# A change to a kernel

A Trainium2 kernel in raw Bass. Each change is traced through the code before it is run; then its result is given, and at the end why.

## The inputs

From the reference program:

~~~python
kernel_name = 'mk_prb_d1_jaxref_r4_10e0ce'
~~~

The reference program's inputs, by name, type and shape:

~~~text
L0_attn_x: float32 [2, 2048, 256]
L0_attn_W_in: float32 [256, 1024]
L0_attn_conv_w: float32 [512, 4]
L0_attn_conv_b: float32 [512]
L0_attn_W_x: float32 [512, 96]
L0_attn_W_dt: float32 [64, 512]
L0_attn_b_dt: float32 [512]
L0_attn_A_log: float32 [512, 16]
L0_attn_D: float32 [512]
L0_attn_W_out: float32 [512, 256]
L0_ffn_ln1_g: float32 [256]
L0_ffn_ln1_b: float32 [256]
L0_ffn_ln2_g: float32 [256]
L0_ffn_ln2_b: float32 [256]
L0_ffn_wq: float32 [256, 256]
L0_ffn_bq: float32 [256]
L0_ffn_wk: float32 [256, 256]
L0_ffn_bk: float32 [256]
L0_ffn_wv: float32 [256, 256]
L0_ffn_bv: float32 [256]
L0_ffn_wo: float32 [256, 256]
L0_ffn_bo: float32 [256]
L0_ffn_gate_w: float32 [256, 8]
L0_ffn_gate_b: float32 [8]
L0_ffn_w1: float32 [8, 256, 1024]
L0_ffn_b1: float32 [8, 1024]
L0_ffn_w2: float32 [8, 1024, 256]
L0_ffn_b2: float32 [8, 256]
~~~

## The kernel

This version passes the check below. Parts that the changes do not touch are left out, as marked.

~~~python
from contextlib import ExitStack
import concourse.bass as bass
from concourse import mybir
ALU = mybir.AluOpType
ACT = mybir.ActivationFunctionType
AX = mybir.AxisListType
F32 = mybir.dt.float32
BF16 = mybir.dt.bfloat16
I32 = mybir.dt.int32
ds = bass.ds
P = 128
BANK = 512
EPS = 1e-5
HEADS = 16
HD = 16
GH = 4
VW = HD + 1
STACK = 6 * HD
Q_PARTS = [0, 0, 1, 0, 2, 1]
K_PARTS = [0, 1, 0, 2, 0, 1]
MT = 256
class Place:
    def __init__(self, nc, ctx, phase):
        self.nc, self.ctx, self.phase = nc, ctx, phase
    def sb(self, name, shape, dt=F32):
        return self.ctx.enter_context(self.nc.sbuf_tensor(f"{self.phase}_{name}", shape, dt))
    def ps(self, name, shape, dt=F32):
        return self.ctx.enter_context(self.nc.psum_tensor(f"{self.phase}_{name}", shape, dt))
    def sem(self, name):
        return self.ctx.enter_context(self.nc.semaphore(f"{self.phase}_{name}"))
class Chain:
    def __init__(self, eng, sem):
        self.eng, self.sem, self.base, self.n = eng, sem, 0, 0
    def at(self, base):
        self.base, self.n = base, 0
    def step(self, ins):
        self.n += 1
        ins.then_inc(self.sem, 1)
        self.eng.wait_ge(self.sem, self.base + self.n)
# ... lines 40 to 46 left out
def make_identity(pool, ident, sem):
    pool.memset(ident[:, :], 0.0).then_inc(sem, 1)
    pool.wait_ge(sem, 1)
    pool.affine_select(out=ident[:, :], in_=ident[:, :], compare_op=ALU.not_equal, fill=1.0,
                       base=0, pattern=[[-1, P]], channel_multiplier=1).then_inc(sem, 1)
def rstd_steps(dve, chain, var, root, r, tmp, var_ready, root_ready, n):
    dve.wait_ge(root_ready, n)
    dve.wait_ge(var_ready, n)
    chain.step(dve.reciprocal(r, root))
    chain.step(dve.tensor_tensor(tmp, r, r, ALU.mult))
    chain.step(dve.tensor_tensor(tmp, tmp, var, ALU.mult))
    chain.step(dve.tensor_scalar(tmp, tmp, -0.5, 1.5, ALU.mult, ALU.add))
    chain.step(dve.tensor_tensor(r, r, tmp, ALU.mult))
def phase_project(nc, x, g1, b1, wq, bq, wk, bk, wv, bv, xn_d, xnT_d, parts_d, v_d, batches):
    T, C = x.shape
    KC = C // P
    TG = BANK // P
    NB = T // batches // BANK
    GB = HEADS // GH
    assert NB % 2 == 0
    with ExitStack() as ctx:
        m = Place(nc, ctx, "proj")
        X = [m.sb(f"x{s}", [P, TG, C]) for s in range(2)]
        HN = [m.sb(f"hn{s}", [P, TG, C]) for s in range(2)]
        ST = m.sb("stats", [P, TG, 6])
        MV = m.sb("meanvar", [P, TG, 2])
        V, ROOT, R, TMP = (m.sb(n, [P, TG]) for n in ("var", "root", "rstd", "tmp"))
# ... lines 74 to 76 left out
        WQK = m.sb("wqk", [P, 2, KC, C])
# ... lines 78 to 80 left out
        ONE = m.sb("one", [1, P])
        ident = m.sb("ident", [P, P])
# ... lines 83 to 85 left out
        VS = [m.sb(f"vs{n}", [P, HEADS, VW]) for n in range(2)]
        pT = [m.ps(f"pT{n}", [P, BANK]) for n in range(4)]
        pQ = [m.ps(f"pQ{n}", [P, BANK]) for n in range(2)]
        pV = [m.ps(f"pV{n}", [P, BANK]) for n in range(2)]
        w_in = m.sem("w_in")
        id_ready = m.sem("id_ready")
# ... lines 92 to 127 left out
        with nc.Block() as block:
            @block.gpsimd
            def _(pool):
                make_identity(pool, ident, id_ready)
                def load_x(c, s):
                    pool.dma_start(X[s][:, :, :], x[ds(c * BANK, BANK), :].rearrange("(t p) c -> p t c", p=P)
# ... lines 134 to 147 left out
                def body(c, u, s, b, cb, left):
                    if left >= 1:
                        scale(c + 1, 1 - s)
                    if left >= 2:
# ... lines 152 to 156 left out
            def _(sp):
# ... lines 158 to 165 left out
                def store_xn(c, u, s):
                    sp.wait_ge(xn_done, c * TG + TG)
                    sp.dma_start(xn_d[ds(c * BANK, BANK), :].rearrange("(t p) c -> p t c", p=P),
                                 X[s][:, :, :]).then_inc(xn_out[s], 16)
                store_xn(0, 0, 0)
                def body(c, u, s, b, cb, left):
                    sp.wait_ge(turned_sb[0], c * KC + 2 * KC)
                    sp.sem_inc(waited_sp, 1)
                    sp.dma_start(xnT_d[:, ds(c * BANK, BANK)].rearrange("(k p) t -> p k t", p=P),
                                 TR[s][0][:, :, :]).then_inc(xnT_out[s], 16)
                    if left >= 1:
                        store_xn(c + 1, u + s, 1 - s)
                    for r in range(4):
                        qk, k = divmod(r, KC)
                        sp.wait_ge(qk_low, c * 4 + (r + 1))
                        sp.sem_inc(waited_sp, 1)
# ... lines 182 to 184 left out
                    for t in range(TG):
                        sp.wait_ge(v_sb, c * TG + (t + 3))
                        sp.dma_start(v_d[ds(b * GB, GB), ds(cb * BANK + t * P, P), :]
                                     .rearrange("g t x -> t g x"), VS[t % 2][:, :, :]
# ... lines 189 to 197 left out
            def _(pe):
                for s in range(2):
                    pe.sem_inc(rows_used[s], 1)
                pe.wait_ge(w_in, 16 * 8)
                pe.wait_ge(id_ready, 2)
                pe.wait_ge(ones_ready, 3)
                def body(c, u, s, b, cb, left):
                    for n in range(2):
# ... lines 206 to 209 left out
                        for k in range(KC):
                            pe.wait_ge(turned_sb[n], c * KC + (k + 1))
                            for t in range(TG):
                                mm = pe.transpose(pT[2 * n + k][:, t * P:(t + 1) * P],
                                                  (X, HN)[n][s][:, t, k * P:(k + 1) * P], ident[:, :])
                            mm.then_inc(turned[n], 1)
                    pe.wait_ge(turned_sb[1], c * KC + 2 * KC)
                    pe.sem_inc(rows_used[s], 1)
                    for r in range(4):
                        qk, k = divmod(r, KC)
                        pe.wait_ge(qk_hi, c * 4 + (r + 1))
                        for kk in range(KC):
                            mm = pe.matmul(pQ[r % 2][:, :], WQK[:, qk, kk, k * P:(k + 1) * P],
                                           TR[s][1][:, kk, :], start=(kk == 0), stop=(kk == KC - 1))
                        mm.then_inc(qk_ps, 1)
# ... lines 225 to 233 left out
            def _(act):
                act.sem_inc(turned_sb[0], KC)
                act.sem_inc(qk_hi, 2)
                act.sem_inc(v_sb, 2)
                for s in range(2):
                    act.sem_inc(xnT_out[s], 16)
                    act.sem_inc(parts_out[s], 16)
                    act.sem_inc(v_out[s], 16)
# ... lines 242 to 248 left out
                def body(c, u, s, b, cb, left):
                    act.wait_ge(xnT_out[s], u * 16 + 16)
                    for k in range(KC):
                        act.wait_ge(turned[0], c * KC + (k + 1))
                        act.copy(TR[s][0][:, k, :], pT[k][:, :]).then_inc(turned_sb[0], 1)
                    for r in range(4):
                        qk, k = divmod(r, KC)
                        if r % 2 == 0 and left >= 1:
                            root(c + 1, r // 2)
                        act.wait_ge(qk_ps, c * 4 + (r + 1))
                        act.wait_ge(qk_r, c * 4 + (r + 1))
                        act.activation(QF[r % 2][:, :], pQ[r % 2][:, :], ACT.Identity,
                                       bias=BQK[:, qk, k:k + 1]).then_inc(qk_f, 1)
                        act.wait_ge(parts_out[r % 2], c * 32 + (16 * (r // 2) + 16))
                        act.activation(QP[r % 2][:, 0, :], pQ[r % 2][:, :], ACT.Identity,
                                       bias=BQK[:, qk, k:k + 1]).then_inc(qk_hi, 1)
                    for t in range(TG):
                        act.wait_ge(v_ps, c * TG + (t + 1))
                        act.wait_ge(v_out[t % 2], c * 32 + (16 * (t // 2) + 16))
                        act.copy(VS[t % 2][:, :, 0:HD],
                                 pV[t % 2][:, 0:C].rearrange("p (h d) -> p h d", d=HD)).then_inc(v_sb, 1)
                chunks(act, body)
            @block.vector
            def _(dve):
                dve.sem_inc(turned_sb[1], KC)
                dve.sem_inc(qk_r, 2)
                dve.memset(ONE[:, :], 1.0).then_inc(ones_ready, 1)
                for n in range(2):
                    dve.memset(VS[n][:, :, HD:VW], 1.0).then_inc(ones_ready, 1)
                chain = Chain(dve, norm_s)
                def variance(c, s, n):
                    for t in range(TG):
                        chain.mark(dve.bn_stats(ST[:, t, :], X[s][:, t, :]))
                    chain.join()
                    dve.sem_inc(waited_v, 1)
                    for t in range(TG):
                        chain.mark(dve.bn_aggr(MV[:, t, :], ST[:, t, :]))
                    chain.join()
                    dve.tensor_scalar(V[:, :], MV[:, :, 1], EPS, None, ALU.add).then_inc(var_ready, 1)
                def normalise(c, s, n):
                    rstd_steps(dve, chain, V[:, :], ROOT[:, :], R[:, :], TMP[:, :],
                               var_ready, root_ready, c * 2 + (n + 1))
                    for t in range(TG):
                        ins = dve.tensor_scalar((X, HN)[n][s][:, t, :], X[s][:, t, :], MV[:, t, 0:1],
                                                R[:, t:t + 1], ALU.subtract, ALU.mult)
                        if n == 0:
                            ins.then_inc(xn_done, 1)
                    if n == 1:
                        ins.then_inc(hn_raw, 1)
                def norm(c, u, s, part):
                    if part == 0:
                        dve.wait_ge(x_in[s], u * 16 + 16)
                        variance(c, s, 0)
                    if part == 1:
                        normalise(c, s, 0)
                        dve.wait_ge(xn_done, c * TG + TG)
                        variance(c, s, 1)
                    if part == 2:
                        dve.wait_ge(rows_used[s], u + 1)
                        normalise(c, s, 1)
                for part in range(3):
                    norm(0, 0, 0, part)
                PER = chain.n
                def body(c, u, s, b, cb, left):
                    chain.at(c * PER + PER)
                    if left >= 1:
                        norm(c + 1, u + s, 1 - s, 0)
                    for k in range(KC):
                        dve.wait_ge(turned[1], c * KC + (k + 1))
                        dve.tensor_copy(TR[s][1][:, k, :], pT[2 + k][:, :]).then_inc(turned_sb[1], 1)
                    for r in range(4):
                        n = r % 2
                        if n == 0 and left >= 1:
                            norm(c + 1, u + s, 1 - s, r // 2 + 1)
                        dve.wait_ge(qk_f, c * 4 + (r + 1))
                        dve.wait_ge(qk_hi, c * 4 + (r + 3))
                        dve.tensor_tensor(QR[n][:, :], QF[n][:, :], QP[n][:, 0, :], ALU.subtract
                                          ).then_inc(qk_r, 1)
                        dve.wait_ge(qk_r, c * 4 + (r + 3))
                        dve.tensor_copy(QP[n][:, 1, :], QR[n][:, :]).then_inc(qk_mid, 1)
                        dve.wait_ge(qk_mid, c * 4 + (r + 1))
                        dve.tensor_tensor(QP[n][:, 2, :], QR[n][:, :], QP[n][:, 1, :], ALU.subtract
                                          ).then_inc(qk_low, 1)
                chunks(dve, body)
def phase_attention(nc, parts_d, v_d, oraw_d, slots_d, batches):
    L = parts_d.shape[3]
    QC = L // BANK
    KT = L // P
    QT = BANK // P
    GC = GH * HD
# ... lines 339 to 344 stand in the diff
    LOADS = 13
    SLOTS, ZR = slots_d.shape[0], 16 * P
    assert RING % QC == 0 and NI % RING == 0 and SM_KT * KT == NSM
    with ExitStack() as ctx:
        m = Place(nc, ctx, "attn")
        KS = [m.sb(f"ks{s}", [P, GH, L], BF16) for s in range(RING)]
        QS = [m.sb(f"qs{s}", [P, GH, BANK], BF16) for s in range(RING)]
        VS = [m.sb(f"vs{s}", [P, KT, GH, VW]) for s in range(RING)]
        PR = [m.sb(f"pr{n}", [P, 2, BANK]) for n in range(4)]
        OE = [m.sb(f"oe{n}", [P, BANK]) for n in range(2)]
# ... lines 355 to 388 stand in the diff
            return i * (RING // QC) + s // QC, s % QC, s, i
        def bodies(eng, body):
            if NI > RING:
                with eng.Fori(0, NI // RING - 1) as i:
                    for s in range(RING):
                        body(i, s, 9)
            for s in range(RING):
                body(NI // RING - 1, s, RING - 1 - s)
        with nc.Block() as block:
            @block.sync
            def _(sp):
                def load(i, s):
                    g, qc, slot, _ = where(i, s)
                    for a in range(6):
                        rows = slice(a * HD, (a + 1) * HD)
                        sp.dma_start(QS[slot][rows, :, :],
                                     parts_d[0, Q_PARTS[a]][ds(g * GC, GC), qc * BANK:(qc + 1) * BANK]
                                     .rearrange("(h c) t -> c h t", c=HD)).then_inc(ops_in[slot], 16)
                        sp.dma_start(KS[slot][rows, :, :],
                                     parts_d[1, K_PARTS[a]][ds(g * GC, GC), :]
                                     .rearrange("(h c) t -> c h t", c=HD)).then_inc(ops_in[slot], 16)
                    sp.dma_start(VS[slot][:, :, :, :],
                                 v_d[ds(g, 1), :, :].rearrange("g (k p) x -> p (g k) x", p=P)
# ... lines 412 to 422 stand in the diff
                    load(0, s)
                max_rows(0, 0)
                sp.wait_ge(zeroed, 1)
                for r in range(0, SLOTS, ZR):
                    k = min(ZR, SLOTS - r) // P
                    sp.dma_start(slots_d[r:r + k * P, :].rearrange("(t p) c -> p t c", p=P),
                                 ZERO[:, :].unsqueeze(1).to_broadcast([P, k, slots_d.shape[1]])
                                 ).then_inc(slots_out, 16)
                def body(i, s, left):
                    if left >= 3:
                        sp.wait_ge(pv_done, i * (RING * KT) + (s * KT + 2))
                        load(i, s + 3)
                    if left >= 1:
                        max_rows(i, s + 1)
                    sp.wait_ge(o_sb, i * RING + (s + 3))
                    sp.dma_start(oraw_d[ds(i * RING + s, 1), :, :].rearrange("i p q -> p (i q)"),
                                 OE[s % 2][:, :]).then_inc(o_out[s % 2], 16)
                bodies(sp, body)
                sp.wait_ge(slots_out, 16 * -(-SLOTS // ZR))
                for n in range(2):
# ... lines 443 to 450 stand in the diff
            @block.tensor
            def _(pe):
                def scores_max(i, s, n0, n1):
                    _, _, slot, use = where(i, s)
                    for n in range(n0, n1):
                        head, rest = divmod(n, QT * QC)
# ... lines 457 to 474 stand in the diff
                        mm = pe.matmul(pS[pair][:, h, :],
                                       KS[slot][0:STACK_M, 2 * pair + h, kt * P:(kt + 1) * P],
                                       QS[slot][0:STACK_M, 2 * pair + h, :], start=True, stop=True)
# ... lines 478 to 493 stand in the diff
                scores(0, 0, 0, 1)
                def body(i, s, left):
                    for kt in range(KT):
                        n = kt * SM_KT
                        ahead = [(i, s, kt + 1)] if kt + 1 < KT else [(i, s + 1, 0)] if left >= 1 else []
                        for pair in range(2):
                            if ahead:
                                scores(*ahead[0], pair)
                            if left >= 2:
                                scores_max(i, s + 2, n + pair * SM_KT // 4, n + (pair + 1) * SM_KT // 4)
# ... lines 504 to 511 stand in the diff
                def copy_out(i, s):
# ... lines 513 to 519 stand in the diff
                    for kt in range(KT):
                        act.wait_ge(pv_done, i * (RING * KT) + (s * KT + kt + 1))
                        for pair in range(2):
                            act.wait_ge(s_ps, i * (RING * 2 * KT) + (s * 2 * KT + kt * 2 + pair + 1))
                            act.activation(PR[2 * (kt % 2) + pair][:, :, :], pS[pair][:, :, :], ACT.Exp,
                                           scale=HD ** -0.5).then_inc(p_sb, 1)
                        if kt == 0:
                            copy_out(i, s)
                bodies(act, body)
                copy_out(NI // RING - 1, RING)
# ... lines 530 to 550 stand in the diff
                    chain.step(dve.tensor_tensor(MR[:, :], MN[:, :], MS[:, 0, :], ALU.subtract))
# ... lines 552 to 559 stand in the diff
                maxima(0, 1, 0, NSM)
# ... lines 561 to 572 stand in the diff
    DI = w_out.shape[0]
    N = a_log.shape[1] // (DI // P)
    R = w_dt.shape[0]
    KC, JT = C // P, DI // P
    NCH = T // BANK
    CB = NCH // batches
    QN = 4
    NQ = N // QN
    TG = BANK // P
    TAPS = conv_w.shape[1] // JT
    NPS = 2 * JT + 1 + JT
    assert NCH % 2 == 0 and CB % 2 == 0 and NQ == 4 and JT == 4
    with ExitStack() as ctx:
        m = Place(nc, ctx, "mamba")
        WIN = m.sb("win", [P, KC, 2 * DI])
        WX = m.sb("wx", [P, JT, R + 2 * N])
        WDT = m.sb("wdt", [R, DI])
        WOUT = m.sb("wout", [P, JT, C])
        CW = m.sb("cw", [P, JT, TAPS])
        CBI = m.sb("cb", [P, JT])
        BDT = m.sb("bdt", [P, JT])
        AN = m.sb("an", [P, JT, N])
        DS = m.sb("ds", [P, JT])
        MK = m.sb("mk", [P, NCH])
        ident = m.sb("ident", [P, P])
        HS = m.sb("hs", [P, JT, N])
        CR = m.sb("cr", [P, JT, TAPS - 1])
        XT = [m.sb(f"xt{s}", [P, KC, BANK]) for s in range(2)]
        XC = m.sb("xc", [P, JT, BANK + TAPS - 1])
        XV = m.sb("xv", [P, JT, BANK])
        XS = [m.sb(f"xs{s}", [P, JT, BANK]) for s in range(2)]
        GT = [m.sb(f"gt{s}", [P, JT, BANK]) for s in range(2)]
        DT = [m.sb(f"dt{s}", [P, JT, BANK]) for s in range(2)]
        U = [m.sb(f"u{s}", [P, JT, BANK]) for s in range(2)]
        DR = m.sb("dr", [R + 2 * N, BANK])
        BQ = [m.sb(f"bq{n}", [P, 2, QN, BANK]) for n in range(2)]
        DA = [m.sb(f"da{n}", [P, QN, BANK]) for n in range(2)]
        DB = [m.sb(f"db{n}", [P, QN, BANK]) for n in range(2)]
        H = [m.sb(f"h{n}", [P, QN, BANK]) for n in range(2)]
        Z = m.sb("z", [P, JT, BANK])
        MO = m.sb("mo", [P, TG, C])
        E = XC[:, :, TAPS - 1:TAPS - 1 + BANK]
        pY = [m.ps(f"pY{j}", [P, BANK]) for j in range(JT)]
        pP = [m.ps(f"pP{n}", [P, BANK]) for n in range(2)]
        pW = [m.ps(f"pW{n}", [P, BANK]) for n in range(2)]
        w_ld = m.sem("w_ld")
        id_ready = m.sem("id_ready")
        ready = m.sem("ready")
        a_ready = m.sem("a_ready")
        xt_in = [m.sem(f"xt_in{s}") for s in range(2)]
        p_ps = m.sem("p_ps")
        p_sb = m.sem("p_sb")
        steps_s = m.sem("steps")
        conv_done = m.sem("conv_done")
        cr_kept = m.sem("cr_kept")
        xc_free = m.sem("xc_free")
        xs_done = m.sem("xs_done")
        bc_out = m.sem("bc_out")
        bc_there = m.sem("bc_there")
        b_in = [m.sem(f"b_in{n}") for n in range(2)]
        c_in = [m.sem(f"c_in{n}") for n in range(2)]
        e_done = m.sem("e_done")
        dt_part = m.sem("dt_part")
        dt_done = m.sem("dt_done")
        u_done = m.sem("u_done")
        da_done = m.sem("da_done")
        db_done = m.sem("db_done")
        scanned = m.sem("scanned")
        hs_kept = m.sem("hs_kept")
        hc_done = m.sem("hc_done")
        y_done = m.sem("y_done")
        z_raw = m.sem("z_raw")
        z_done = m.sem("z_done")
        w_ps = m.sem("w_ps")
        w_sb = m.sem("w_sb")
        mo_out = m.sem("mo_out")
        UNITS = NQ * JT
        def bodies(eng, body):
            body(0, 0, 0, True, NCH == 1, NCH > 2)
            looped = max(0, (NCH - 3) // 2)
# ... lines 653 to 658 left out
        with nc.Block() as block:
            @block.sync
            def _(sp):
# ... lines 662 to 673 left out
                def load_rows(c, q, n, done):
                    rows = bc_d[ds(c, 1), n * N + q * QN:n * N + (q + 1) * QN, :]
                    sp.dma_start(BQ[q % 2][:, n, :, :],
                                 rows.rearrange("c n t -> c (n t)").to_broadcast([P, QN * BANK])
                                 ).then_inc(done[q % 2], 16)
                def load_b(c, q):
                    if q == 0:
                        sp.wait_ge(bc_out, c * 16 + 16)
                        sp.sem_inc(bc_there, 1)
# ... lines 683 to 722 left out
            def _(pool):
                pool.sem_inc(db_done, 8)
                make_identity(pool, ident, id_ready)
# ... lines 726 to 743 left out
                def body(c, u, s, first, last, more):
                    for k in range(UNITS):
                        q, j = divmod(k, JT)
# ... lines 747 to 760 left out
            def _(act):
                act.wait_ge(w_ld, 16 * 9)
                act.activation(AN[:, :, :], AN[:, :, :], ACT.Exp).then_inc(a_ready, 1)
                def bank(s, n):
                    return pP[(s + n) % 2]
                def conv_in(c, s, tiles=range(JT)):
                    act.wait_ge(xc_free, c + 1)
                    for j in tiles:
                        act.wait_ge(p_ps, c * NPS + (j + 1))
                        act.copy(XC[:, j, TAPS - 1:], bank(s, j)[:, :])
                        act.activation(XV[:, j, :], bank(s, j)[:, :], ACT.Identity,
# ... lines 772 to 776 left out
                def gate_out(c, s, tiles=range(JT)):
                    for j in tiles:
                        n = 2 * JT + 1 + j
                        act.wait_ge(p_ps, c * NPS + (n + 1))
                        act.activation(GT[s][:, j, :], bank(s, n)[:, :], ACT.Silu).then_inc(p_sb, 1)
                def low_rank(c, s, first=False):
# ... lines 783 to 785 left out
                    act.copy(DR[:, :], bank(s, JT)[0:R + 2 * N, :]).then_inc(p_sb, 1)
                def dt_raw(c, s, tiles=range(JT)):
                    for j in tiles:
                        n = JT + 1 + j
                        act.wait_ge(p_ps, c * NPS + (n + 1))
                        act.activation(XV[:, j, :], bank(s, n)[:, :], ACT.Identity, bias=BDT[:, j:j + 1]
# ... lines 792 to 802 left out
                def decay(c, s, k):
                    q, j = divmod(k, JT)
# ... lines 805 to 809 left out
                def mo_copy(c):
                    act.wait_ge(mo_out, c * 16 + 16)
                    for n in range(2):
                        act.wait_ge(w_ps, c * 2 + (n + 3))
                        act.copy(MO[:, 2 * n:2 * n + 2, :], pW[n][:, :]).then_inc(w_sb, 1)
                act.sem_inc(p_sb, 2)
                act.sem_inc(w_sb, 2)
                act.sem_inc(mo_out, 16)
# ... lines 818 to 852 left out
            def _(pe):
                def into(c, s, n, pairs, rows=P):
                    pe.wait_ge(p_sb, c * NPS + (n + 1))
                    for i, (w, x) in enumerate(pairs):
                        mm = pe.matmul(pP[(s + n) % 2][0:rows, :], w, x, start=(i == 0),
                                       stop=(i == len(pairs) - 1))
                    mm.then_inc(p_ps, 1)
                def project_in(c, u, s, half, tiles=range(JT)):
                    pe.wait_ge(xt_in[s], u * 16 + 16)
                    for j in tiles:
                        w = slice((half * JT + j) * P, (half * JT + j + 1) * P)
                        into(c, s, half * (2 * JT + 1) + j, [(WIN[:, k, w], XT[s][:, k, :]) for k in range(KC)])
# ... lines 865 to 871 left out
                def project_out(c):
                    pe.wait_ge(z_done, c * JT + JT)
                    for n in range(2):
                        pe.wait_ge(w_sb, c * 2 + (n + 1))
                        for t in range(2):
                            for j in range(JT):
                                mm = pe.matmul(pW[n][:, t * C:(t + 1) * C],
                                               Z[:, j, (2 * n + t) * P:(2 * n + t + 1) * P],
                                               WOUT[:, j, :], start=(j == 0), stop=(j == JT - 1))
                        mm.then_inc(w_ps, 1)
                pe.sem_inc(y_done, 2)
                pe.sem_inc(w_ps, 2)
                pe.wait_ge(w_ld, 16 * 9)
                pe.wait_ge(id_ready, 2)
# ... lines 886 to 889 left out
                def body(c, u, s, first, last, more):
                    if not last:
                        project_in(c + 1, u + s, 1 - s, 0, (0, 1))
                    for k in range(UNITS):
                        q, j = divmod(k, JT)
# ... lines 895 to 897 left out
                        for n in range(QN):
                            mm = pe.matmul(pY[j][:, :], ident[:, :], H[k % 2][:, n, :],
                                           start=(q == 0 and n == 0), stop=(q == NQ - 1 and n == QN - 1))
                        mm.then_inc(y_done, 1)
# ... lines 902 to 920 left out
            def _(dve):
                def conv(c, s, chain):
                    dve.wait_ge(p_sb, c * NPS + (JT + 2))
                    chain.step(dve.tensor_scalar(XC[:, :, 0:TAPS - 1], CR[:, :, :], MK[:, ds(c, 1)],
                                                 None, ALU.mult))
                    for k in range(TAPS - 1):
                        for j in range(JT):
                            ins = dve.scalar_tensor_tensor(out=XV[:, j, :], in0=XC[:, j, k:k + BANK],
# ... lines 929 to 932 left out
                        if k < TAPS - 2:
                            chain.step(ins)
# ... lines 935 to 952 left out
                dve.sem_inc(xc_free, 1)
                dve.sem_inc(scanned, 2)
                dve.sem_inc(hc_done, 8)
                dve.sem_inc(z_raw, JT)
                chain.step(dve.memset(MK[:, :], 1.0))
                for b in range(batches):
                    chain.step(dve.memset(MK[:, b * CB:b * CB + 1], 0.0))
                chain.step(dve.memset(HS[:, :, :], 0.0))
                chain.step(dve.memset(CR[:, :, :], 0.0))
# ... lines 962 to 969 left out
                def body(c, u, s, first, last, more):
# ... lines 971 to 974 left out
                    for k in range(UNITS):
                        q, j = divmod(k, JT)
# ... lines 977 to 1004 left out
def phase_route(nc, x, xn_d, mo_d, oraw_d, wo, bo, g2, b2, gate_w, gate_b, slots_d, BASE, SLOT, TE, batches):
    T, C = x.shape
    NT, KC, TG = T // P, C // P, BANK // P
# ... lines 1008 to 1010 left out
    GB = HEADS // GH
    QC = NB
    RING = min(4, NB)
    assert NB % RING == 0
    with ExitStack() as ctx:
# ... lines 1016 to 1019 left out
        GBI = m.sb("gb", [1, NE])
        G = m.sb("g", [P, C])
        B = m.sb("b", [P, C])
        ONE = m.sb("one", [1, P])
        ident = m.sb("ident", [P, P])
# ... lines 1025 to 1031 left out
        HN = m.sb("hn", [P, NT, C])
# ... lines 1033 to 1046 left out
        pA = [m.ps(f"pA{n}", [P, C]) for n in range(TG)]
        pT = [m.ps(f"pT{n}", [P, 2, KC, P]) for n in range(2)]
        pG = m.ps("pG", [P, NT, NE])
        pCN = m.ps("pCN", [P, 2, NT, NE])
        w_in = m.sem("w_in")
        id_ready = m.sem("id_ready")
# ... lines 1053 to 1062 left out
        chain_s = m.sem("chain")
# ... lines 1064 to 1076 left out
        def use(b, cb):
            return b * NB + cb, b * (NB // RING) + cb // RING
        def chunks(eng, body):
            def batch(b, last):
                for cb in range(NB):
                    c, u = use(b, cb)
# ... lines 1083 to 1087 left out
        with nc.Block() as block:
            @block.sync
            def _(sp):
# ... lines 1091 to 1096 left out
                def body(b, cb, c, u, s, last):
                    sp.wait_ge(base_s, c * 2 + 2)
                    for k in range(KC):
                        for g in range(2):
                            raw = oraw_d[ds(b * (GB * QC) + (2 * k + g) * QC + cb, 1), :, :] \
                                .rearrange("i (h r) q -> h (i r) q", r=P // GH)
                            half = slice(g * GH * HD, (g + 1) * GH * HD)
                            sp.dma_start(OT[s][half, k, :], raw[:, 0:HD, :]).then_inc(o_in[s], 16)
                            sp.dma_start(SM[s][half, k, :],
                                         raw[:, HD:VW, :].to_broadcast([GH, HD, BANK])).then_inc(o_in[s], 16)
                    rows = ds(c * BANK, BANK)
                    sp.dma_start(XN[s][:, :, :], xn_d[rows, :].rearrange("(t p) c -> p t c", p=P)
                                 ).then_inc(o_in[s], 16)
                    for n, src in enumerate((x, mo_d)):
                        sp.dma_start(XR[s][:, n, :, :], src[rows, :].rearrange("(t p) c -> p t c", p=P)
# ... lines 1112 to 1114 left out
            def _(pool):
                make_identity(pool, ident, id_ready)
# ... lines 1117 to 1123 left out
                pool.sem_inc(base_s, 2 * RING)
                def body(b, cb, c, u, s, last):
# ... lines 1126 to 1137 left out
                    pool.sem_inc(waited_p, 1)
# ... lines 1139 to 1147 left out
            def _(pe):
                pe.wait_ge(w_in, 16 * 6)
                pe.wait_ge(id_ready, 2)
# ... lines 1151 to 1161 left out
                def gate(n):
                    pe.wait_ge(t_sb, n + 1)
                    for h in range(2):
# ... lines 1165 to 1168 left out
                        mm = pe.matmul(pG[:, t, :], ONE[:, :], GBI[:, :], start=False, stop=True)
                    mm.then_inc(g_ps, 1)
                for n in range(NT // 2):
# ... lines 1172 to 1174 left out
                    for h in range(2):
                        for k in range(KC):
                            mm = pe.transpose(pT[n % 2][:, h, k, :], HN[:, 2 * n + h, k * P:(k + 1) * P],
                                              ident[:, :])
                    mm.then_inc(t_ps, 1)
# ... lines 1180 to 1186 left out
            def _(act):
# ... lines 1188 to 1190 left out
                for n in range(NT // 2):
# ... lines 1192 to 1194 left out
                    act.copy(HT[n % 2][:, :, :, :], pT[n % 2][:, :, :, :]).then_inc(t_sb, 1)
            @block.vector
            def _(dve):
# ... lines 1198 to 1201 left out
                dve.sem_inc(x1_read, TG)
# ... lines 1203 to 1212 left out
                def body(b, cb, c, u, s, last):
                    if not last:
                        scale(*use(b, cb + 1), (cb + 1) % RING)
                    norm.at(c * PER)
                    for t in range(TG):
# ... lines 1218 to 1222 left out
                        dve.sem_inc(waited_v, 1)
                        dve.bn_stats(ST[:, t:t + 1, :], row).then_inc(x1_read, 1)
                    dve.wait_ge(x1_read, c * TG + 2 * TG)
                    dve.sem_inc(waited_v, 1)
# ... lines 1227 to 1244 left out
                chain.step(dve.tensor_copy(LG[:, :, :], pG[:, :, :]))
                chain.step(dve.tensor_reduce(MXL[:, :], LG[:, :, :], AX.X, ALU.max))
                chain.step(dve.tensor_tensor(EQ[:, :, :], LG[:, :, :], over_e(MXL[:, :]), ALU.is_equal))
                chain.step(dve.tensor_tensor(EQ[:, :, :], EQ[:, :, :], over_t(WT[:, :]), ALU.mult))
                chain.step(dve.tensor_reduce(MW[:, :], EQ[:, :, :], AX.X, ALU.max))
                chain.step(dve.tensor_copy(EQ[:, :, :], over_t(WT[:, :])))
# ... lines 1251 to 1254 left out
                chain.step(dve.tensor_copy(TOT[:, :, :], pCN[:, 1, :, :]))
# ... lines 1256 to 1258 left out
                chain.step(ins)
                chain.step(dve.tensor_tensor(POS[:, :, :], INC[:, :, :], TOT[:, :, :], ALU.subtract))
                chain.step(dve.tensor_tensor(POS[:, :, :], POS[:, :, :], pCN[:, 0, :, :], ALU.add))
                chain.step(dve.tensor_scalar(CNT[:, :], INC[:, NT - 1, :], float(MT - 1), None, ALU.add))
                chain.step(dve.tensor_copy(CNTI[:, :], CNT[:, :]))
                chain.step(dve.tensor_scalar(CNTI[:, :], CNTI[:, :], MT.bit_length() - 1, None,
                                             ALU.logical_shift_right))
                chain.step(dve.tensor_copy(NBF[:, :], CNTI[:, :]))
                chain.step(dve.tensor_tensor_scan(BEND[:, :], UNIT[:, 0:NE], NBF[:, :], 0.0, ALU.mult, ALU.add))
                chain.step(dve.tensor_tensor(BST[:, :], BEND[:, :], NBF[:, :], ALU.subtract))
                chain.step(dve.scalar_tensor_tensor(out=POS[:, :, :], in0=over_t(BST[:, :]), scalar=float(MT),
                                                    in1=POS[:, :, :], op0=ALU.mult, op1=ALU.add))
                chain.step(dve.tensor_tensor(POS[:, :, :], POS[:, :, :], OH[:, :, :], ALU.mult))
                chain.step(dve.tensor_reduce(MW[:, :], POS[:, :, :], AX.X, ALU.add))
                dve.tensor_copy(SLOT[:, :], MW[:, :]).then_inc(slot_done, 1)
                shape = [P, NTL, NE]
                chain.step(dve.tensor_tensor(CMP[:, :, :], JT[:, :].unsqueeze(2).to_broadcast(shape),
                                             BEND[:, :].unsqueeze(1).to_broadcast(shape), ALU.is_ge))
                chain.step(dve.tensor_reduce(TEF[:, :], CMP[:, :, :], AX.X, ALU.add))
                chain.step(dve.tensor_scalar(TEF[:, :], TEF[:, :], float(NE - 1), None, ALU.min))
                chain.step(dve.tensor_copy(TE[:, :], TEF[:, :]))
def phase_experts(nc, w1, b1, w2, b2, slots_d, ys_d, TE):
    E, C, F = w1.shape
    NTL = TE.shape[1]
    KC, KF, TT = C // P, F // P, MT // P
    with ExitStack() as ctx:
# ... lines 1285 to 1290 left out
        XT = [m.sb(f"xt{s}", [P, KC, MT]) for s in range(2)]
        HM = [m.sb(f"hm{s}", [P, KF, MT]) for s in range(2)]
        YO = [m.sb(f"yo{s}", [P, TT, C]) for s in range(2)]
        ONE = m.sb("one", [1, P])
        ident = m.sb("ident", [P, P])
        pT = [m.ps(f"pT{n}", [P, KC, MT]) for n in range(2)]
        pH = [m.ps(f"pH{n}", [P, 2, MT]) for n in range(KF // 2)]
        pY = [m.ps(f"pY{n}", [P, TT, C]) for n in range(2)]
        id_ready = m.sem("id_ready")
# ... lines 1300 to 1319 left out
        with nc.Block() as block:
            @block.sync
            def _(sp):
                def load(j, s):
                    e = sp.value_load(TE[0:1, ds(j, 1)], min_val=0, max_val=E - 1)
                    sp.dma_start(XR[s][:, :, :],
                                 slots_d[ds(j * MT, MT), :].rearrange("(t p) c -> p t c", p=P)
# ... lines 1327 to 1334 left out
                for s in range(2):
                    sp.sem_inc(y_out[s], 16)
                load(0, 0)
                def body(j, u, s, last):
# ... lines 1339 to 1344 left out
                    sp.dma_start(ys_d[ds(j * MT, MT), :].rearrange("(t p) c -> p t c", p=P),
# ... lines 1346 to 1350 left out
            def _(pool):
                make_identity(pool, ident, id_ready)
            @block.tensor
            def _(pe):
                def turn(j, u, s):
                    pe.wait_ge(x_in[s], u * 16 + 16)
                    pe.wait_ge(x_sb, j + 1)
                    for k in range(KC):
                        for t in range(TT):
                            mm = pe.transpose(pT[s][:, k, t * P:(t + 1) * P],
                                              XR[s][:, t, k * P:(k + 1) * P], ident[:, :])
                    mm.then_inc(x_ps, 1)
                pe.sem_inc(y_ps, 2)
                pe.wait_ge(id_ready, 2)
                pe.wait_ge(one_ready, 1)
                turn(0, 0, 0)
                def body(j, u, s, last):
                    pe.wait_ge(x_sb, j + 3)
                    pe.wait_ge(w1_in[s], u * 32 + 32)
                    for n in range(NH):
                        pe.wait_ge((h_act, h_dve)[n % 2], j * (NH // 2) + (n // 2 + 1))
                        for f in range(2 * n, 2 * n + 2):
                            for k in range(KC):
                                mm = pe.matmul(pH[n][:, f % 2, :], W1[s][:, k, f * P:(f + 1) * P],
                                               XT[s][:, k, :], start=(k == 0), stop=(k == KC - 1))
                        mm.then_inc(h_ps, 1)
# ... lines 1377 to 1380 left out
                    for t in range(TT):
# ... lines 1382 to 1387 left out
                        mm = pe.matmul(pY[s][:, t, :], ONE[:, :], B2[s][:, :], start=False, stop=True)
                    mm.then_inc(y_ps, 1)
                bodies(pe, body)
            @block.scalar
            def _(act):
                act.sem_inc(h_act, NH // 2)
                act.sem_inc(y_sb, 2)
                def body(j, u, s, last):
# ... lines 1396 to 1404 left out
                    act.copy(YO[s][:, :, :], pY[s][:, :, :]).then_inc(y_sb, 1)
                bodies(act, body)
            @block.vector
            def _(dve):
                dve.memset(ONE[:, :], 1.0).then_inc(one_ready, 1)
                dve.sem_inc(x_sb, 2)
                dve.sem_inc(h_dve, NH // 2)
# ... lines 1412 to 1427 left out
def phase_output(nc, ys_d, out, BASE, SLOT):
    T, C = out.shape
    NT, TG = T // P, BANK // P
    with ExitStack() as ctx:
# ... lines 1432 to 1436 left out
        with nc.Block() as block:
# ... lines 1438 to 1444 left out
            def _(dve):
                for g in range(NT // TG):
                    rows = slice(g * TG, (g + 1) * TG)
                    dve.wait_ge(got[g], 16 * TG)
                    dve.tensor_tensor(Y[:, rows, :], Y[:, rows, :], BASE[:, rows, :], ALU.add).then_inc(added, 1)
# ... lines 1450 to 1456 left out
def build(nc, a, out, batches):
    x = a["x"]
    T, C = x.shape
# ... lines 1460 to 1463 left out
    NTL = T // MT + E - 1
# ... lines 1465 to 1469 left out
    v_d = scratch("v_d", [batches * HEADS // GH, L, GH * VW])
    bc_d = scratch("bc_d", [NCH, N2, BANK])
    mo_d = scratch("mo_d", [T, C])
    oraw_d = scratch("oraw_d", [batches * HEADS // GH * (L // BANK), P, BANK])
    slots_d = scratch("slots_d", [NTL * MT, C])
    ys_d = scratch("ys_d", [NTL * MT, C])
# ... lines 1476 to 1480 left out
    with ExitStack() as ctx:
        m = Place(nc, ctx, "kept")
        BASE = m.sb("base", [P, T // P, C])
        SLOT = m.sb("slot", [P, T // P], I32)
# ... lines 1485 to 1521 left out
~~~

## The check

Each version is built for the chip and then run in the instruction-level simulator with its race detector on. The run must end, and the outputs must be finite and agree with the reference within bounds. A version can fail by a data race, a semaphore race, a deadlock, NaN or inf, wrong values, a read of memory that it has not written, or a refusal by the build. The simulator fills memory that was never written with NaN and refuses most reads of bytes that still belong to an earlier tile.

## Change 1, to the kernel above

~~~diff
--- before.py
+++ after.py
@@ -339,6 +339,7 @@
     NG = batches * HEADS // GH
     NI = NG * QC
     RING = 4
+    NX = 3
     NSM = GH * QT * QC
     SM_KT = NSM // KT
     STACK_M = STACK + 3
@@ -355,34 +356,34 @@
         MX = m.sb("mx", [P, NSM])
         MN = m.sb("mn", [P, GH * QT])
         MR = m.sb("mr", [P, GH * QT])
-        MS = m.sb("ms", [P, P // (GH * QT), GH * QT], BF16)
-        MB = [m.sb(f"mb{n}", [P, P], BF16) for n in range(2)]
+        MS = m.sb("ms", [P, 4, GH * QT], BF16)
+        MT = [m.sb(f"mt{n}", [P, 2, 32], BF16) for n in range(2)]
         ZERO = m.sb("zero", [P, slots_d.shape[1]])
-        ident = m.sb("ident", [P, P])
-        identb = m.sb("identb", [P, P], BF16)
         pS = [m.ps(f"pS{n}", [P, 2, BANK]) for n in range(2)]
-        pX = [m.ps(f"pX{n}", [P, BANK]) for n in range(2)]
-        pO = [m.ps(f"pO{n}", [P, BANK]) for n in range(2)]
+        pX = [m.ps(f"pX{n}", [P, BANK]) for n in range(NX)]
+        pO = m.ps("pO", [P, BANK])
         ops_in = [m.sem(f"ops_in{s}") for s in range(RING)]
         mrow_in = [m.sem(f"mrow_in{s}") for s in range(RING)]
-        id_ready = m.sem("id_ready")
         ones_ready = m.sem("ones_ready")
-        rest_zero = m.sem("rest_zero")
         zeroed = m.sem("zeroed")
         slots_out = m.sem("slots_out")
         x_ps = m.sem("x_ps")
         x_max = m.sem("x_max")
         mchain_s = m.sem("mchain")
         m_split = m.sem("m_split")
-        m_ps = m.sem("m_ps")
-        m_sb = m.sem("m_sb")
+        m_turned = m.sem("m_turned")
         s_ps = m.sem("s_ps")
         p_sb = m.sem("p_sb")
         pv_done = m.sem("pv_done")
         o_sb = m.sem("o_sb")
         o_out = [m.sem(f"o_out{n}") for n in range(2)]
-        def turned_max(s):
-            return pO[s % 2].bitcast(BF16)[:, 0:P]
+        def bank(s, n):
+            return (s % RING + n) % NX
+        def freed(s, n):
+            if n >= NX:
+                return n - NX + 1
+            before = [k - NSM for k in range(NSM) if bank(s - 1, k) == bank(s, n)]
+            return max(before) + 1
         def where(i, s):
             i = i + s // RING if s >= RING else i
             s = s % RING
@@ -412,11 +413,15 @@
                                  ).then_inc(ops_in[slot], 16)
                 def max_rows(i, s):
                     _, _, slot, _ = where(i, s)
-                    sp.wait_ge(m_sb, i * RING + (s + 1))
+                    sp.wait_ge(m_turned, i * RING + (s + 1))
                     for a in range(3):
-                        sp.dma_start(QS[slot][STACK + a:STACK + a + 1, :, :],
-                                     MB[s % 2][a * GH * QT:(a + 1) * GH * QT, :]
-                                     ).then_inc(mrow_in[slot], 16)
+                        half, j = divmod(a * GH * QT, 32)
+                        rows = QS[slot][STACK + a:STACK + a + 1, :, :].rearrange(
+                            "o h (t g i) -> o (h t) g i", g=P // 32, i=32)
+                        for g in range(P // 32):
+                            sp.dma_start(rows[:, :, g, :],
+                                         MT[s % 2][g * 32 + j:g * 32 + j + GH * QT, half, :]
+                                         ).then_inc(mrow_in[slot], 16)
                 for n in range(2):
                     sp.sem_inc(o_out[n], 32)
                 for s in range(3):
@@ -443,8 +448,6 @@
                     sp.wait_ge(o_out[n], 16 * (NI // 2 + 2))
             @block.gpsimd
             def _(pool):
-                make_identity(pool, ident, id_ready)
-                pool.wait_ge(id_ready, 2)
                 for s in range(RING):
                     pool.memset(KS[s][STACK:STACK_M, :, :], 1.0).then_inc(ones_ready, 1)
                     pool.wait_ge(ones_ready, s + 1)
@@ -457,18 +460,15 @@
                         qt, part = divmod(rest, QC)
                         if n == 0:
                             pe.wait_ge(ops_in[slot], use * (16 * LOADS) + 16 * LOADS)
-                        pe.wait_ge(x_max, i * (RING * NSM) + (s * NSM + n + 1))
-                        pe.matmul(pX[n % 2][:, :], QS[slot][0:STACK, head, qt * P:(qt + 1) * P],
+                        if s > 0 or n >= NX:
+                            pe.wait_ge(x_max, i * (RING * NSM) + (s * NSM + freed(s, n)))
+                        pe.matmul(pX[bank(s, n)][:, :], QS[slot][0:STACK, head, qt * P:(qt + 1) * P],
                                   KS[slot][0:STACK, head, part * BANK:(part + 1) * BANK],
                                   start=True, stop=True).then_inc(x_ps, 1)
-                def max_turn(i, s):
-                    pe.wait_ge(o_sb, i * RING + (s + 1))
-                    pe.wait_ge(m_split, i * RING + (s + 1))
-                    pe.transpose(turned_max(s), MS[:, :, :], identb[:, :]).then_inc(m_ps, 1)
                 def scores(i, s, kt, pair):
                     _, _, slot, use = where(i, s)
                     if kt == 0 and pair == 0:
-                        pe.wait_ge(mrow_in[slot], use * 48 + 48)
+                        pe.wait_ge(mrow_in[slot], use * 192 + 384)
                     z = s * 2 * KT + kt * 2 + pair
                     pe.wait_ge(p_sb, i * (RING * 2 * KT) + (z + 1))
                     for h in range(2):
@@ -478,16 +478,15 @@
                     mm.then_inc(s_ps, 1)
                 def values(i, s, kt):
                     pe.wait_ge(p_sb, i * (RING * 2 * KT) + (s * 2 * KT + kt * 2 + 4))
+                    if kt == 0:
+                        pe.wait_ge(o_sb, i * RING + (s + 2))
                     for h in range(GH):
-                        mm = pe.matmul(pO[s % 2][32 * h:32 * h + VW, :], VS[s][:, kt, h, :],
+                        mm = pe.matmul(pO[32 * h:32 * h + VW, :], VS[s][:, kt, h, :],
                                        PR[2 * (kt % 2) + h // 2][:, h % 2, :],
                                        start=(kt == 0), stop=(kt == KT - 1))
                     mm.then_inc(pv_done, 1)
                 pe.sem_inc(pv_done, 2)
-                pe.wait_ge(id_ready, 3)
                 scores_max(0, 0, 0, NSM)
-                pe.wait_ge(rest_zero, 1)
-                max_turn(0, 0)
                 scores_max(0, 1, 0, NSM)
                 pe.wait_ge(ones_ready, RING)
                 scores(0, 0, 0, 0)
@@ -504,8 +503,6 @@
                         values(i, s, kt)
                         if left >= 2:
                             scores_max(i, s + 2, n + SM_KT // 2, n + SM_KT)
-                        if kt == 2 and left >= 1:
-                            max_turn(i, s + 1)
                 bodies(pe, body)
             @block.scalar
             def _(act):
@@ -513,7 +510,7 @@
                     n = (s - 1) % 2
                     act.wait_ge(o_out[n], i * (16 * RING // 2) + (16 * ((s - 1) // 2) + 32))
                     act.wait_ge(pv_done, i * (RING * KT) + (s * KT + 2))
-                    act.copy(OE[n][:, :], pO[n][:, :]).then_inc(o_sb, 1)
+                    act.copy(OE[n][:, :], pO[:, :]).then_inc(o_sb, 1)
                 act.sem_inc(p_sb, 2)
                 act.wait_ge(o_sb, 1)
                 def body(i, s, left):
@@ -530,21 +527,19 @@
             @block.vector
             def _(dve):
                 chain = Chain(dve, mchain_s)
-                chain.step(dve.memset(pO[0][:, :], 0.0))
-                dve.memset(pO[1][:, :], 0.0).then_inc(o_sb, 1)
-                dve.wait_ge(id_ready, 2)
-                dve.tensor_copy(identb[:, :], ident[:, :]).then_inc(id_ready, 1)
-                dve.memset(MS[:, 3:, :], 0.0).then_inc(rest_zero, 1)
+                dve.memset(pO[:, :], 0.0).then_inc(o_sb, 1)
+                chain.step(dve.memset(MS[:, 3, :], 0.0))
                 dve.memset(ZERO[:, :], 0.0).then_inc(zeroed, 1)
-                dve.sem_inc(x_max, 2)
+                for slot in range(RING):
+                    dve.sem_inc(mrow_in[slot], 192)
                 def maxima(i, s, n0, n1):
                     for n in range(n0, n1):
                         dve.wait_ge(x_ps, i * (RING * NSM) + (s * NSM + n + 1))
-                        dve.tensor_reduce(MX[:, n:n + 1], pX[n % 2][:, :], AX.X, ALU.max
+                        dve.tensor_reduce(MX[:, n:n + 1], pX[bank(s, n)][:, :], AX.X, ALU.max
                                           ).then_inc(x_max, 1)
                 def split(i, s):
                     chain.at(i * (RING * 4) + (s * 4 + 1))
-                    dve.wait_ge(x_max, i * (RING * NSM) + ((s + 1) * NSM + 2))
+                    dve.wait_ge(x_max, i * (RING * NSM) + (s + 1) * NSM)
                     chain.step(dve.tensor_reduce(MN[:, :], MX[:, :].rearrange("p (x a) -> p x a", a=QC),
                                                  AX.X, ALU.max, negate=True))
                     chain.step(dve.tensor_copy(MS[:, 0, :], MN[:, :]))
@@ -552,8 +547,10 @@
                     chain.step(dve.tensor_copy(MS[:, 1, :], MR[:, :]))
                     dve.tensor_tensor(MS[:, 2, :], MR[:, :], MS[:, 1, :], ALU.subtract).then_inc(m_split, 1)
                 def turned(i, s):
-                    dve.wait_ge(m_ps, i * RING + (s + 1))
-                    dve.tensor_copy(MB[s % 2][:, :], turned_max(s)).then_inc(m_sb, 1)
+                    dve.wait_ge(m_split, i * RING + (s + 1))
+                    if s > 0:
+                        dve.wait_ge(mrow_in[(s + 2) % RING], i * 192 + (384 if s >= 2 else 192))
+                    dve.transpose(MT[s % 2][:, :, :], MS[:, :, :]).then_inc(m_turned, 1)
                 maxima(0, 0, 0, NSM)
                 split(0, 0)
                 turned(0, 0)
@@ -561,12 +558,9 @@
                 def body(i, s, left):
                     if left >= 1:
                         split(i, s + 1)
-                    if left >= 2:
-                        maxima(i, s + 2, 0, 3 * SM_KT)
-                    if left >= 1:
                         turned(i, s + 1)
                     if left >= 2:
-                        maxima(i, s + 2, 3 * SM_KT, NSM)
+                        maxima(i, s + 2, 0, NSM)
                 bodies(dve, body)
 def phase_mamba(nc, xnT_d, w_in, conv_w, conv_b, w_x, w_dt, b_dt, a_log, d_skip, w_out, bc_d, mo_d, batches):
     C, T = xnT_d.shape
~~~

### Trace

1. Hunks in order.
 - Constants: `NX = 3` is added.
 - Buffers: `MS` shrinks to [P,4,16] bf16. `MB` and the identities go, and `MT` [P,2,32] bf16 ×2 arrives. `pX` becomes three banks and `pO` one.
 - Semaphores: `id_ready`, `rest_zero`, `m_ps`, `m_sb` go; `m_turned` is new.
 - Helpers: `bank` and `freed` are new.
 - SP: `max_rows` issues 12 DMAs per step.
 - Pool: the identity is dropped.
 - PE: `scores_max` gets new waits, `max_turn` is gone, `scores` waits for `use * 192 + 384`, and `values` waits on `o_sb`.
 - ACT: it copies the single `pO`.
 - DVE: new initialisation, and `turned` does a vector transpose.

2. Space and names. PSUM holds `pS` 2×2 banks, `pX` 3, `pO` 1, a total of 8 of 8 as before. SBUF shrinks. `MT` shadows the module's 256 only inside `phase_attention`, whose lines never use the constant. Every user of the removed semaphores, `identb` and `turned_max` is removed too.

3. Does the bank rotation hold? KT = 4·QC and NSM = 16·QC, so SM_KT = 4.
 - Take QC = 2, NSM = 32. For s=0, n=0,1,2 go to banks 0,1,2 unwaited; n=3 waits for 1 reduce, the one that read bank 0.
 - For s=1, n=0 the bank is 1. In block 0, k=31 also has bank 1, so `freed` is -1+1 = 0 and the wait is x_max ≥ 32. This is tight but right.
 - For s=4, bank(4,n) = n%3 and bank(3,k) = k%3. n=0 matches k=30, so `freed` = -1 and the wait is 4·32-1 = 127, which covers block 3's reduce 30.
 - For s=5, `bank(s - 1, k)` uses 4%4 = 0, the bank of ring position 0. The next loop trip begins with s=2, whose predecessor uses bank(1,·), the same as bank(5,·).
 - Block sizes 16 and 64 go through the same search.
 - DVE reads `pX[bank(s, n)]` with the same s. No collision is found.

4. x_max now starts at 0. `split` waits for (s+1)·NSM, exactly the reduces through block s, and the next `maxima` is issued after `split` has stepped its read of MX. This closes.

5. Is the transposed layout right? The Trainium skill's VectorE page describes independent 32×32 blocks, so MT[32g+r, b, i] = MS[32g+i, column 32b+r].
 - Column a·16+x puts a=0 at half 0 j 0, a=1 at half 0 j 16, a=2 at half 1 j 0. That matches `divmod(a * GH * QT, 32)`.
 - x = head·4+qt, and `"o h (t g i) -> o (h t) g i"` places it at h·512+t·128+g·32+i. The (h t) merge is legal, since 512 = 4·128.
 - The destination has 16×32 elements and the source 16×32, in the same order.
 - Both transpose operands are bf16 SBUF, 64 elements per partition, 128 partitions. Whether the builder accepts [P,4,16] against [P,2,32] is not settled by the printed lines or by the Trainium skill.

6. Who writes the operand? MS columns 0 to 2 come from `split`. Column 3 comes from the memset, which `chain.step` waits for. `split` has four steps and its base is s·4+1, with the MS memset as the one initial step in place of the old pO memset. `turned` waits for m_split before reading. All 64 columns are initialised.

7. Can split(s+1) overwrite MS while transpose(s) reads it? No wait names m_turned on DVE. Between them stands maxima, whose x_max increments come from later VectorE instructions, and `split` waits for the last one. The Trainium skill's PSUM page calls the VectorE queue strict FIFO, so that completion also covers the transpose. In the tail, the last split follows a body with left=2, which still ran maxima. Closed on every trip.

8. MT reuse. `turned(i, s)` overwrites MT[s%2], last read by step s-2's DMAs, slot (s+2)%4.
 - Each round adds 12·16 = 192, on top of the initial 192.
 - For s=2, i=0 the wait is 384: slot 0 round 0 landed. For s=4 the wait is on slot 2 for i·192+384, right.
 - For s=1, i=0, slot 3 needs 192, the initial value; for i=1 it needs 384, round 0 of slot 3.
 - PE waits use·192+384, the full total. A slot's next round starts at turned(s+4), after turned(s+2) waited for this one, so no two rounds mix. The Trainium skill's DMA page warns that a partial count says nothing; every threshold here is a full round. The initial increment precedes m_turned in DVE program order, so it also precedes the DMAs.

9. Removing `max_turn` removes one of PE's links to max_rows, the one through its transpose. May QS rows 96..98 be overwritten while scores read them?
 - SP body(s) writes slot s+1, last used by step s-3. With left ≥ 3, SP first waits pv_done for s·KT+2, which includes 2 initial counts and so all values through s-1. Matmuls complete in order, so scores(s-3) are finished.
 - In the tail, let e be the last step. The last such wait is in body e-3 and covers e-4. Body e-1 writes slot e, whose earlier user is e-4. Still covered.

10. Single pO. The DVE memset gives o_sb 1; ACT waits for it, and copy_out(0,0) gives 2. `values(0,0,0)` waits for 2. At step s the wait s+2 is met by copy_out(s), which read step s-1 after pv_done s·KT+2. For s=1 that is o_sb ≥ 3. Later kt trips write with no copy pending until the next copy_out waits for them all. Rows 17..31 of each quadrant keep the memset zeros, so the full-bank copy reads written bytes.

11. Is there a cycle through the o_sb wait? copy_out(s) needs both kt=0 score groups, which PE issued in body s-1, plus values(s-1). Both precede values(s,0) on PE. It also needs o_out for an OE two steps old: at s=3 this is 48, from store 0, and SP issues that after copy_out(1). Scores(s+1) need max_rows(s+1), which SP issues before waiting for copy_out(s+1). DVE turned(s+1) needs only step s-1's rows, already landed. No cycle appears. At start, turned(0,0) waits for no DMA, so mrow_in[0] reaches 384.

12. Weighing. The riskiest new access is the max-row DMA without PE's turn in its path; SP's pv_done wait closes it, tail included. MS reuse is closed by the x_max wait. What remains is the builder's view of the differently shaped transpose operands and of an increment of 192. Nothing printed makes either a failure, so a pass is forecast.

Verdict before the run: it passes the check (chance of passing: 82 in 100).

### Result

The version passed the check. It also gave the right result on a Trainium2 chip.

## Why change 1 passed

A near version failed with a data race:

~~~text
PsumBankConflict: PSUM bank conflict (core 0): PE WRITE(attn_pO) and the earlier Activation READ(attn_pO) both use PSUM bank 7, partitions 0-31, and nothing orders them: the earlier instruction is Activation instruction #868 and engine PE is only synchronized with Activation instructions through #867.
Prior Instruction I-9959 : ACT TensorCopy wait:S[attn_pv_done]>=R[Activation_tmp_9956] out=[dt.float32@attn_oe1_set:[[512, 128], [1, 512]]] in=[dt.float32@attn_pO_set:[[512, 128], [1, 512]]]  update:S[attn_o_sb]++1
[cut]
~~~

From that version to this one:

~~~diff
--- before.py
+++ after.py
@@ -480,5 +480,5 @@
                     pe.wait_ge(p_sb, i * (RING * 2 * KT) + (s * 2 * KT + kt * 2 + 4))
                     if kt == 0:
-                        pe.wait_ge(o_sb, i * RING + (s + 1))
+                        pe.wait_ge(o_sb, i * RING + (s + 2))
                     for h in range(GH):
                         mm = pe.matmul(pO[32 * h:32 * h + VW, :], VS[s][:, kt, h, :],
~~~

The place most easily broken is `pO`, which went from two banks to one. `copy_out(i, s)` reads the result of step s-1 while the first matmul of `values(i, s, 0)` is about to overwrite the same bank with `start=(kt == 0)`.

The DVE memset brings `o_sb` to 1, and each `copy_out` adds 1. After `copy_out` of step s the count is therefore s+2 within a trip. `pe.wait_ge(o_sb, i * RING + (s + 2))` makes PE wait for exactly that copy.

The near version waited for s+1. That is already met by the memset at step 0, and by the previous step's copy afterwards. Its message names this pair: PE WRITE(attn_pO) against Activation instruction #868, a copy into `attn_oe1` that updates `attn_o_sb`, in bank 7. PE was ordered only through #867. That is likely the second kt=0 Exp, which the `p_sb` wait covers and which ACT issues just before `copy_out`.

The deciding rule comes from the message and the Trainium skill's PSUM page: two engines on one bank and quadrant need an order. The old code had `pO[s % 2]`, so step s wrote the other bank from the one `copy_out` was reading. With one bank, only the wait separates them. The near version on a chip: not run.

The trace in hindsight. Step 10 decided it: it counts the memset as 1, `copy_out(0,0)` as 2, and matches `values` at step s with s+2. Step 11 shows that the stronger wait makes no cycle. Step 12 ranked the max-row DMA as the riskiest access, while the near version's run shows that the single `pO` is one count away from a race. The result settles the doubts left open in steps 5 and 12: the build accepts the transpose between [P,4,16] and [P,2,32], and the increment of 192. The chip run gave the right result for this version, so those two also work there.

To carry over. When a double-buffered PSUM tile becomes a single bank, recount the writer's wait so that it covers the copy of the immediately preceding step, including the initial increment, then check that the stronger wait closes no cycle.
